# The opening loads of a mixture-of-experts and step-matrix kernel are moved into one packed flat DRAM input, with slices cut on the device side

A Trainium2 kernel in raw Bass, reviewed for correctness before it was run.

## The reference

~~~python
import numpy as np
import jax
import jax.numpy as jnp
def _softmax(x, axis=-1):
    return jax.nn.softmax(x, axis=axis)
def _gelu(x):
    return jax.nn.gelu(x, approximate=True)
def _silu(x):
    return jax.nn.silu(x)
def _sigmoid(x):
    return jax.nn.sigmoid(x)
def _layernorm(x, axis=-1, eps=1e-05):
    m = jnp.mean(x, axis=axis, keepdims=True)
    v = jnp.var(x, axis=axis, keepdims=True)
    return (x - m) / jnp.sqrt(v + eps)
def _scatter_add(tgt, idx, src, axis=0):
    return tgt.at[idx].add(src)
def _segment_sum(src, seg, n):
    return jax.ops.segment_sum(src, seg, n)
kernel_name = 'mk_cond_resid_d2_seqx_r8_de8ce0'
def setup_inputs(seed: int=0):
    np.random.seed(seed)
    _w = jnp.asarray
    def _rec_inputs():
        import jax
        import jax.numpy as jnp
        _rk = jax.random.key(seed)
        x = -0.0005207 + 1.001 * jax.random.normal(jax.random.fold_in(_rk, 1), (16, 128, 128), jnp.float32)
        _lenS = 128 - jax.random.randint(jax.random.fold_in(_rk, 7), (16,), 0, max(1, 128 // 4) + 1, jnp.int32)
        _lenS2 = 128 - jax.random.randint(jax.random.fold_in(_rk, 8), (16,), 0, max(1, 128 // 4) + 1, jnp.int32)
        fside_Bx8_0 = jax.random.uniform(jax.random.fold_in(_rk, 11), (16, 8), jnp.float32, 0.0, 0.556406)
        condB_sharedgateprob = jax.random.uniform(jax.random.fold_in(_rk, 12), (16,), jnp.float32, 0.0, 0.794948)
        itok_B_1_98 = jax.random.randint(jax.random.fold_in(_rk, 13), (16,), 1, 99, jnp.int32)
        return (x, fside_Bx8_0, condB_sharedgateprob, itok_B_1_98)
    x, fside_Bx8_0, condB_sharedgateprob, itok_B_1_98 = _rec_inputs()
    def _L0_cond_setup():
        import jax, jax.numpy as jnp
        import numpy as np
        E, B, S, D, F = (8, 2, 128, 128, 512)
        key = jax.random.key(seed)
        ks = jax.random.split(key, 9)
        sc_d = 1.0 / np.sqrt(D)
        sc_f = 1.0 / np.sqrt(F)
        hidden_states = jax.random.normal(ks[0], (B, S, D), dtype=jnp.float32)
        gating_probs = jax.nn.softmax(jax.random.normal(ks[1], (B, E), dtype=jnp.float32), axis=-1)
        shared_gate_prob = jax.nn.sigmoid(jax.random.normal(ks[2], (B, 1), dtype=jnp.float32))
        Wg = jax.random.normal(ks[3], (E, D, F), dtype=jnp.float32) * sc_d
        Wu = jax.random.normal(ks[4], (E, D, F), dtype=jnp.float32) * sc_d
        Wd = jax.random.normal(ks[5], (E, F, D), dtype=jnp.float32) * sc_f
        Sg = jax.random.normal(ks[6], (D, F), dtype=jnp.float32) * sc_d
        Su = jax.random.normal(ks[7], (D, F), dtype=jnp.float32) * sc_d
        Sd = jax.random.normal(ks[8], (F, D), dtype=jnp.float32) * sc_f
        return {'hidden_states': hidden_states, 'gating_probs': gating_probs, 'shared_gate_prob': shared_gate_prob, 'Wg': Wg, 'Wu': Wu, 'Wd': Wd, 'Sg': Sg, 'Su': Su, 'Sd': Sd}
    _L0_cond_all = _L0_cond_setup()
    _L0_cond_in = {k: v for k, v in _L0_cond_all.items() if k in ('Wg', 'Wu', 'Wd', 'Sg', 'Su', 'Sd')}
    del _L0_cond_all
    def _L1_cond_setup():
        import jax, jax.numpy as jnp
        import numpy as np
        B = 128
        D = 128
        K = 100
        key = jax.random.key(seed)
        kx, kt, ks = jax.random.split(key, 3)
        x = jax.random.normal(kx, (B, D, D), dtype=jnp.float32)
        T = jax.random.normal(kt, (K, D, D), dtype=jnp.float32)
        fwd_steps = jax.random.randint(ks, (B,), 1, K + 1, dtype=jnp.int64)
        return {'x': x, 'fwd_steps': fwd_steps, 'T': T}
    _L1_cond_all = _L1_cond_setup()
    _L1_cond_in = {k: v for k, v in _L1_cond_all.items() if k in ('T',)}
    del _L1_cond_all
    return {'x': x, 'fside_Bx8_0': fside_Bx8_0, 'condB_sharedgateprob': condB_sharedgateprob, 'itok_B_1_98': itok_B_1_98, 'L0_cond_Wg': _L0_cond_in['Wg'], 'L0_cond_Wu': _L0_cond_in['Wu'], 'L0_cond_Wd': _L0_cond_in['Wd'], 'L0_cond_Sg': _L0_cond_in['Sg'], 'L0_cond_Su': _L0_cond_in['Su'], 'L0_cond_Sd': _L0_cond_in['Sd'], 'L1_cond_T': _L1_cond_in['T']}
def reference(x, fside_Bx8_0, condB_sharedgateprob, itok_B_1_98, L0_cond_Wg, L0_cond_Wu, L0_cond_Wd, L0_cond_Sg, L0_cond_Su, L0_cond_Sd, L1_cond_T):
    import jax
    import jax.numpy as jnp
    def _L0_cond_ref(hidden_states, gating_probs, shared_gate_prob, Wg, Wu, Wd, Sg, Su, Sd):
        import jax, jax.numpy as jnp
        import numpy as np
        E, B, S, D, F = (8, 2, 128, 128, 512)
        h = hidden_states
        g = jnp.einsum('bsd,edf->ebsf', h, Wg)
        u = jnp.einsum('bsd,edf->ebsf', h, Wu)
        expert_outs = jnp.einsum('ebsf,efd->ebsd', jax.nn.silu(g) * u, Wd)
        expert_output = jnp.einsum('be,ebsd->bsd', gating_probs, expert_outs)
        shared = jnp.einsum('bsf,fd->bsd', jax.nn.silu(h @ Sg) * (h @ Su), Sd)
        sg = shared_gate_prob[:, :, None]
        return (1.0 - sg) * expert_output + sg * shared
    def _L1_cond_ref(x, fwd_steps, T):
        import jax, jax.numpy as jnp
        import numpy as np
        B = 128
        D = 128
        K = 100
        Tb = T[fwd_steps - 1]
        return jnp.einsum('bij,bjk->bik', Tb, x)
    x = x + _L0_cond_ref(x, fside_Bx8_0, condB_sharedgateprob[:, None], L0_cond_Wg, L0_cond_Wu, L0_cond_Wd, L0_cond_Sg, L0_cond_Su, L0_cond_Sd)
    x = x + _L1_cond_ref(x, itok_B_1_98, L1_cond_T)
    return x
_drawn_inputs = setup_inputs
def setup_inputs(seed=0):
    import zlib
    import numpy as np
    out = dict(_drawn_inputs(seed))
    spreads = {}
    factors = {}
    for name, (base, spread) in spreads.items():
        noise = np.random.default_rng([zlib.crc32(name.encode()), seed]).standard_normal(out[name].shape)
        drawn = base * np.exp(spread * noise) if base else spread * noise
        out[name] = jnp.asarray(drawn.astype(out[name].dtype))
    for name, factor in factors.items():
        out[name] = (out[name] * factor).astype(out[name].dtype)
    return out
~~~

## The kernel before

This version passed the check below.

~~~python
from contextlib import ExitStack
import concourse.bass as bass
from concourse import mybir
P = 128
F32 = mybir.dt.float32
F32R = mybir.dt.float32r
ALU = mybir.AluOpType
ACT = mybir.ActivationFunctionType
def moe_then_step_kernel(
    nc: bass.Bass,
    xT: bass.AP,
    side: bass.AP,
    step: bass.AP,
    W_gu0: bass.AP,
    W_gu1: bass.AP,
    W_gu: bass.AP,
    W_d0: bass.AP,
    W_all: bass.AP,
    TT: bass.AP,
    z: bass.AP,
    out: bass.AP,
):
    S, B, D = out.shape
    E = W_all.shape[0]
    NC = W_all.shape[2]
    K = TT.shape[0]
    assert S == P and D == P
    BT = 4
    NT = B // BT
    W = BT * S
    U = NT * NC
    N_LOOP = (E - 2) * U
    LATE = N_LOOP + U
    N = LATE + 2 * U
    HR = 4
    LAG = 2
    PEEL_ACT = 6
    PEEL_DVE = 5
    EARLY = 4
    assert NC == 4 and NT == 4 and E % 2 == 0
    groups = [(E - 2, t) for t in range(NT)]
    groups += [(E - 1, t) for t in range(NT - 1)] + [(E, t) for t in range(NT - 1)]
    groups += [(E - 1, NT - 1), (E, NT - 1)]
    def place(k):
        return k // U % 2, k % U // NC, k % NC
    def late_place(n):
        e, t = groups[(n - N_LOOP) // NC]
        return e % 2, t, n % NC
    with ExitStack() as ctx:
        def sb(name, shape, dt=F32):
            return ctx.enter_context(nc.sbuf_tensor(name, shape, dt))
        def sem(name):
            return ctx.enter_context(nc.semaphore(name))
        zero = sb("zero", [P, P])
        x_hi = sb("x_hi", [P, NT + 1, W], F32R)
        x_lo = sb("x_lo", [P, NT + 1, W], F32R)
        w_raw = sb("w_raw", [P, 2, NC, 3, P])
        w_hi = sb("w_hi", [P, 2, NC, 3, P], F32R)
        w_lo = sb("w_lo", [P, 2, NC, 3, P], F32R)
        silu_g = sb("silu_g", [P, 2, W])
        h_hi = sb("h_hi", [P, HR, W], F32R)
        h_lo = sb("h_lo", [P, HR, W], F32R)
        scaled = sb("scaled", [P, 2, W])
        acc = sb("acc", [P, NT, W])
        yT = sb("yT", [P, NT, W])
        yB = sb("yB", [P, NT - 1, W])
        y = sb("y", [P, B, D])
        res = sb("res", [P, B, D])
        T_plus = sb("T_plus", [P, B, P])
        ident = sb("ident", [P, P])
        side_b = sb("side_b", [P, (E + 1) * B])
        rest_b = sb("rest_b", [P, B])
        coef = sb("coef", [P, (E + 1) * B])
        silu_0 = sb("silu_0", [P, 1])
        g_bank = [ctx.enter_context(nc.psum_tensor(f"g_bank{i}", [P, W], F32)) for i in range(2)]
        u_bank = [ctx.enter_context(nc.psum_tensor(f"u_bank{i}", [P, W], F32)) for i in range(HR)]
        o_bank = [ctx.enter_context(nc.psum_tensor(f"o_bank{i}", [P, W], F32)) for i in range(2)]
        x_in = [sem(f"x_in{i}") for i in range(3)]
        wc0_in = [sem(f"wc0_in{i}") for i in range(3)]
        wd0_in = sem("wd0_in")
        w_in = [sem(f"w_in{s}") for s in range(2)]
        c_in = sem("c_in")
        T_in = sem("T_in")
        yB_done = sem("yB_done")
        z_out = sem("z_out")
        y_in = [sem(f"y_in{t}") for t in range(NT - 1)]
        late_done = sem("late_done")
        zero_done = sem("zero_done")
        ident_done = sem("ident_done")
        coef_step = sem("coef_step")
        xs_step = sem("xs_step")
        x_rounded = sem("x_rounded")
        w0_rounded = sem("w0_rounded")
        w_rounded = sem("w_rounded")
        w_ready = sem("w_ready")
        g_done = sem("g_done")
        g_read = sem("g_read")
        u_done = sem("u_done")
        h_done = sem("h_done")
        h_rounded = sem("h_rounded")
        split_done = sem("split_done")
        o_done = sem("o_done")
        scaled_done = sem("scaled_done")
        acc_done = sem("acc_done")
        T_done = sem("T_done")
        yT_done = sem("yT_done")
        y_turned = sem("y_turned")
        y_done = sem("y_done")
        r_done = sem("r_done")
        res_done = sem("res_done")
        stored = sem("stored")
        parts = [(t * BT, BT) for t in range(NT - 2)] + [((NT - 2) * BT + h, BT // 2) for h in (0, BT // 2)]
        parts += [((NT - 1) * BT + b, 1) for b in range(BT)]
        HALF = NT - 2
        SINGLE = NT
        def part_bank(i):
            b, nb = parts[i]
            return [o_bank[0], g_bank[0], g_bank[1], o_bank[0]][i] if nb > 1 else u_bank[b % BT]
        MOVED = NT - 1
        SUM = [LATE + NC * (NT + t) + LAG for t in range(MOVED)]
        SUM_BANK = [o_bank[(len(groups) - 1 - d) % 2] for d in (4, 3, 2)]
        SCALE_LAST = LATE + 2 * U - LAG
        STEP_0 = LATE + 24
        COPY_0 = LATE + 25
        Q = 32
        with nc.Block() as block:
            @block.sync
            def _(sp):
                def load_expert(slot, e):
                    sp.dma_start(w_raw[:, slot, :, :, :], W_all[e, :, :, :, :].rearrange("a p c m f -> (a p) c m f")).then_inc(w_in[slot], 16)
                def load_x(t0, t1, s):
                    sp.dma_start(acc[:, t0:t1, :], xT[t0:t1, :, :].rearrange("t p w -> p t w")).then_inc(s, 16)
                load_x(0, 1, x_in[0])
                sp.dma_start(w_raw[:, 0, 0, 0:2, :], W_gu0[:, :, :]).then_inc(wc0_in[0], 16)
                sp.dma_start(w_raw[:, 0, 1, 0:2, :], W_gu1[:, :, :]).then_inc(wc0_in[1], 16)
                sp.dma_start(w_raw[:, 0, 2:NC, 0:2, :], W_gu[:, :, :, :]).then_inc(wc0_in[2], 16)
                sp.dma_start(w_raw[:, 0, :, 2, :], W_d0[:, :, :]).then_inc(wd0_in, 16)
                load_x(1, 2, x_in[1])
                sp.dma_start(side_b[:, :], side).then_inc(c_in, 16)
                load_x(2, NT, x_in[2])
                load_expert(1, slice(0, 1))
                sp.wait_ge(split_done, EARLY)
                with sp.Fori(1, E // 2) as pair:
                    for slot in range(2):
                        sp.wait_ge(w_ready, 2 * NC * pair + NC * (slot - 1))
                        load_expert(slot, bass.ds(2 * pair + slot - 1, 1))
                with sp.Fori(0, B) as b:
                    which = sp.value_load(step[bass.ds(b, 1)].rearrange("(a n) -> a n", a=1), min_val=1, max_val=K)
                    sp.dma_start(T_plus[:, bass.ds(b, 1), :], TT[bass.ds(which - 1, 1), :, :].rearrange("n j i -> j n i")).then_inc(T_in, 16)
                sp.wait_ge(w_ready, NC * (E - 1))
                load_expert(0, slice(E - 1, E))
                for t in range(MOVED):
                    sp.wait_ge(yB_done, t + 1)
                    sp.dma_start(z[t, :, :, :].rearrange("b p f -> p b f"),
                                 yB[:, t, :].rearrange("p (b f) -> p b f", b=BT)).then_inc(z_out, 16)
                    sp.wait_ge(z_out, 16 * (t + 1))
                    for q in range(P // Q):
                        sp.dma_start(y[q * Q:(q + 1) * Q, t * BT:(t + 1) * BT, :].rearrange("p b (i c) -> p (b i) c", c=Q),
                                     z[t, :, :, q * Q:(q + 1) * Q].rearrange("b (i p) c -> p (b i) c", p=Q)).then_inc(y_in[t], 16)
                def store(first, last):
                    b0, b1 = parts[first][0], parts[last][0] + parts[last][1]
                    sp.dma_start(out[:, b0:b1, :], res[:, b0:b1, :]).then_inc(stored, 16)
                sp.wait_ge(res_done, 1)
                store(0, 0)
                sp.wait_ge(late_done, 1)
                store(1, 1)
                sp.wait_ge(late_done, 2)
                store(HALF, HALF)
                sp.wait_ge(res_done, 2)
                store(HALF + 1, HALF + 1)
                sp.wait_ge(res_done, 3)
                store(SINGLE, SINGLE)
                sp.wait_ge(late_done, 3)
                sp.wait_ge(res_done, 4)
                store(SINGLE + 1, SINGLE + 2)
            @block.gpsimd
            def _(pool):
                nc.gpsimd.memset(ident[:, :], 0.0).then_inc(ident_done, 1)
                pool.wait_ge(ident_done, 1)
                nc.gpsimd.affine_select(out=ident[:, :], in_=ident[:, :], compare_op=ALU.not_equal, fill=1.0, base=0,
                                        pattern=[[-1, P]], channel_multiplier=1).then_inc(ident_done, 1)
                def low_part(slot, c, m):
                    return nc.gpsimd.tensor_tensor(w_lo[:, slot, c, m, :], w_raw[:, slot, c, m, :],
                                                   w_hi[:, slot, c, m, :].bitcast(F32), ALU.subtract)
                def split_chunk(slot, c, count):
                    nc.gpsimd.tensor_copy(w_hi[:, slot, c, :, :], w_raw[:, slot, c, :, :]).then_inc(w_rounded, 1)
                    pool.wait_ge(w_rounded, count + 1)
                    low_part(slot, c, slice(0, 3)).then_inc(w_ready, 1)
                pool.wait_ge(w0_rounded, 2)
                low_part(0, 0, slice(0, 2)).then_inc(w_ready, 1)
                pool.wait_ge(split_done, EARLY - 1)
                low_part(0, 3, slice(0, 2)).then_inc(w_ready, 1)
                for half in range(2):
                    pool.wait_ge(w0_rounded, 4 + half)
                    low_part(0, slice(2 * half, 2 * half + 2), 2).then_inc(w_ready, 1)
                def split_x(t):
                    pool.wait_ge(x_rounded, t + 1)
                    nc.gpsimd.tensor_tensor(x_lo[:, t, :], acc[:, t, :], x_hi[:, t, :].bitcast(F32),
                                            ALU.subtract).then_inc(acc_done, 1)
                split_x(1)
                pool.wait_ge(c_in, 16)
                share_b = side_b[:, E * B:(E + 1) * B]
                nc.gpsimd.tensor_scalar(rest_b[:, :], share_b, -1.0, 1.0, ALU.mult, ALU.add).then_inc(coef_step, 1)
                nc.gpsimd.tensor_copy(coef[:, E * B:(E + 1) * B], share_b).then_inc(coef_step, 1)
                pool.wait_ge(coef_step, 2)
                nc.gpsimd.tensor_tensor(coef[:, 0:E * B].rearrange("p (e b) -> p e b", b=B),
                                        side_b[:, 0:E * B].rearrange("p (e b) -> p e b", b=B),
                                        rest_b[:, :].unsqueeze(1).to_broadcast([P, E, B]), ALU.mult).then_inc(coef_step, 1)
                for t in range(2, NT):
                    split_x(t)
                share = coef[:, E * B + B - BT:E * B + B].unsqueeze(2).to_broadcast([P, BT, S])
                nc.gpsimd.tensor_tensor(yT[:, NT - 1, :].rearrange("p (b s) -> p b s", b=BT),
                                        acc[:, NT - 1, :].rearrange("p (b s) -> p b s", b=BT), share, ALU.mult).then_inc(xs_step, 1)
                pool.wait_ge(xs_step, 1)
                nc.gpsimd.tensor_copy(x_hi[:, NT, :], yT[:, NT - 1, :]).then_inc(xs_step, 1)
                pool.wait_ge(xs_step, 2)
                nc.gpsimd.tensor_tensor(x_lo[:, NT, :], yT[:, NT - 1, :], x_hi[:, NT, :].bitcast(F32), ALU.subtract).then_inc(xs_step, 1)
                def add_group(group, t):
                    pool.wait_ge(acc_done, group + NT - 1)
                    pool.wait_ge(scaled_done, group + 1)
                    nc.gpsimd.tensor_tensor(acc[:, t, :], acc[:, t, :], scaled[:, t % 2, :], ALU.add).then_inc(acc_done, 1)
                def add_and_split(e, par, t):
                    slot = (par + 1) % 2
                    if t == 0:
                        pool.wait_ge(w_in[slot], 8 * e + 16)
                    add_group(NT * (e + par) + t, t)
                    if t < 2:
                        for c in (2 * t, 2 * t + 1):
                            split_chunk(slot, c, NC * (e + par) + c)
                with pool.Fori(0, E - 2, 2) as e:
                    for par in range(2):
                        for t in range(NT):
                            add_and_split(e, par, t)
                for t in range(NT):
                    add_and_split(E - 2, 0, t)
                for t in range(NT - 1):
                    add_and_split(E - 2, 1, t)
                def add_unit(t):
                    tile = slice(t * BT, (t + 1) * BT)
                    nc.gpsimd.tensor_tensor(T_plus[:, tile, :], T_plus[:, tile, :],
                                            ident[:, :].unsqueeze(1).to_broadcast([P, BT, P]), ALU.add).then_inc(T_done, 1)
                pool.wait_ge(T_in, 16 * B)
                for t in range(NT):
                    add_unit(t)
                add_group(E * NT - 1, NT - 1)
            @block.scalar
            def _(act):
                def silu(n, k):
                    act.wait_ge(g_done, n + 1)
                    nc.scalar.activation(silu_g[:, k % 2, :], g_bank[k % 2][:, :], ACT.Silu).then_inc(g_read, 1)
                def round_h(n, k):
                    act.wait_ge(h_done, n + 1)
                    nc.scalar.activation(h_hi[:, k % HR, :], u_bank[k % HR][:, :], ACT.Copy).then_inc(h_rounded, 1)
                def copy_y(i):
                    b, nb = parts[i]
                    act.wait_ge(y_turned, i - SINGLE + 1)
                    nc.scalar.activation(y[:, b:b + nb, :], part_bank(i)[:, 0:nb * D].rearrange("p (b d) -> p b d", b=nb),
                                         ACT.Copy).then_inc(y_done, 1)
                def round_x(t):
                    act.wait_ge(x_in[min(t, 2)], 16)
                    nc.scalar.activation(x_hi[:, t, :], acc[:, t, :], ACT.Copy).then_inc(x_rounded, 1)
                def round_w0(c, m):
                    nc.scalar.activation(w_hi[:, 0, c, m, :], w_raw[:, 0, c, m, :], ACT.Copy).then_inc(w0_rounded, 1)
                act.wait_ge(zero_done, 1)
                nc.scalar.activation(silu_0[:, :], zero[:, 0:1], ACT.Silu)
                act.wait_ge(wc0_in[0], 16)
                for m in range(2):
                    round_w0(0, m)
                act.wait_ge(wc0_in[1], 16)
                round_w0(1, slice(0, 2))
                silu(0, 0)
                act.wait_ge(wd0_in, 16)
                round_w0(slice(0, 2), 2)
                silu(1, 1)
                round_h(0, 0)
                round_w0(slice(2, NC), 2)
                round_x(1)
                for n in range(2, PEEL_ACT):
                    silu(n, n)
                    round_h(n - 1, n - 1)
                    if n >= PEEL_ACT - 2:
                        round_x(NT - PEEL_ACT + n)
                with act.Fori(0, N - U, U) as n0:
                    for k in range(PEEL_ACT, U + PEEL_ACT):
                        silu(n0 + k, k)
                        round_h(n0 + k - 1, k - 1)
                for n in range(N - U + PEEL_ACT, N + 1):
                    if n < N:
                        silu(n, n)
                    round_h(n - 1, n - 1)
                def copy_late(i):
                    b, nb = parts[i]
                    act.wait_ge(r_done, i + 1)
                    nc.scalar.activation(res[:, b:b + nb, :], part_bank(i)[:, 0:nb * D].rearrange("p (b d) -> p b d", b=nb),
                                         ACT.Copy).then_inc(late_done, 1)
                copy_late(1)
                copy_late(HALF)
                for i in range(SINGLE, len(parts)):
                    copy_y(i)
                copy_late(SINGLE + 1)
                copy_late(SINGLE + 3)
                act.wait_ge(late_done, 4)
                act.dma_start(out[:, B - 1:B, :], res[:, B - 1:B, :]).then_inc(stored, 16)
            @block.vector
            def _(dve):
                def make_h(n, k):
                    dve.wait_ge(g_read, n + 1)
                    dve.wait_ge(u_done, n + 1)
                    nc.vector.tensor_tensor(u_bank[k % HR][:, :], u_bank[k % HR][:, :], silu_g[:, k % 2, :],
                                            ALU.mult).then_inc(h_done, 1)
                def split_h(n, k):
                    dve.wait_ge(h_rounded, n + 1)
                    nc.vector.tensor_tensor(h_lo[:, k % HR, :], u_bank[k % HR][:, :], h_hi[:, k % HR, :].bitcast(F32),
                                            ALU.subtract).then_inc(split_done, 1)
                def scale_group(m, t, done, bank):
                    dve.wait_ge(o_done, done)
                    dve.wait_ge(acc_done, m + NT - 2)
                    nc.vector.tensor_tensor(scaled[:, t % 2, :].rearrange("p (b s) -> p b s", b=BT),
                                            bank[:, :].rearrange("p (b s) -> p b s", b=BT),
                                            coef[:, bass.ds(m * BT, BT)].unsqueeze(2).to_broadcast([P, BT, S]),
                                            ALU.mult).then_inc(scaled_done, 1)
                def add_shared(b):
                    t, j = divmod(b, BT)
                    s = slice(j * S, (j + 1) * S)
                    nc.vector.scalar_tensor_tensor(out=yT[:, t, s], in0=SUM_BANK[t][:, s], scalar=coef[:, E * B + b:E * B + b + 1],
                                                   in1=acc[:, t, s], op0=ALU.mult, op1=ALU.add).then_inc(yT_done, 1)
                def copy_result(i):
                    b, nb = parts[i]
                    dve.wait_ge(r_done, i + 1)
                    nc.vector.tensor_copy(res[:, b:b + nb, :], part_bank(i)[:, 0:nb * D].rearrange("p (b d) -> p b d", b=nb))\
                        .then_inc(res_done, 1)
                nc.vector.memset(zero[:, :], 0.0).then_inc(zero_done, 1)
                dve.wait_ge(x_in[0], 16)
                nc.vector.tensor_copy(x_hi[:, 0, :], acc[:, 0, :]).then_inc(x_rounded, 1)
                dve.wait_ge(x_rounded, 1)
                nc.vector.tensor_tensor(x_lo[:, 0, :], acc[:, 0, :], x_hi[:, 0, :].bitcast(F32), ALU.subtract).then_inc(split_done, 1)
                dve.wait_ge(w0_rounded, 3)
                nc.vector.tensor_tensor(w_lo[:, 0, 1, 0:2, :], w_raw[:, 0, 1, 0:2, :], w_hi[:, 0, 1, 0:2, :].bitcast(F32),
                                        ALU.subtract).then_inc(split_done, 1)
                dve.wait_ge(wc0_in[2], 16)
                nc.vector.tensor_copy(w_hi[:, 0, 2:NC, 0:2, :], w_raw[:, 0, 2:NC, 0:2, :]).then_inc(split_done, 1)
                dve.wait_ge(split_done, EARLY - 1)
                nc.vector.tensor_tensor(w_lo[:, 0, 2, 0:2, :], w_raw[:, 0, 2, 0:2, :], w_hi[:, 0, 2, 0:2, :].bitcast(F32),
                                        ALU.subtract).then_inc(split_done, 1)
                make_h(0, 0)
                make_h(1, 1)
                split_h(0, 0)
                for n in range(2, PEEL_DVE):
                    make_h(n, n)
                    split_h(n - 1, n - 1)
                with dve.Fori(0, (E - 1) * NT, NT) as m0:
                    for k in range(PEEL_DVE, U + PEEL_DVE):
                        if k == NC + LAG:
                            dve.wait_ge(coef_step, 3)
                        if k in range(NC + LAG, U + PEEL_DVE, NC):
                            t = (k - NC - LAG) // NC
                            scale_group(m0 + t, t, m0 + t + 1, o_bank[t % 2])
                        make_h(m0 * NC + k, k)
                        split_h(m0 * NC + k - 1, k - 1)
                for n in range(LATE + PEEL_DVE, N + 1):
                    if n in range(LATE + NC + LAG, SUM[0], NC):
                        t = (n - LATE - NC - LAG) // NC
                        scale_group((E - 1) * NT + t, t, (E - 1) * NT + t + 1, o_bank[t % 2])
                    if n == SCALE_LAST:
                        scale_group(E * NT - 1, NT - 1, (E + 1) * NT - 1, o_bank[0])
                    if n in SUM:
                        t = SUM.index(n)
                        dve.wait_ge(o_done, E * NT + t)
                        dve.wait_ge(acc_done, E * NT + t)
                        for j in range(BT):
                            add_shared(t * BT + j)
                    if n - 1 in SUM:
                        t = SUM.index(n - 1)
                        dve.wait_ge(yT_done, BT * (t + 1))
                        nc.vector.transpose(yB[:, t, :], yT[:, t, :]).then_inc(yB_done, 1)
                    if n == COPY_0:
                        copy_result(0)
                    if n < N:
                        make_h(n, n)
                    split_h(n - 1, n - 1)
                dve.wait_ge(o_done, (E + 1) * NT)
                dve.wait_ge(acc_done, NT - 1 + E * NT)
                for half in range(2):
                    s = slice(half * 2 * S, (half + 1) * 2 * S)
                    nc.vector.tensor_tensor(yT[:, NT - 1, s], o_bank[1][:, s], acc[:, NT - 1, s], ALU.add).then_inc(yT_done, 1)
                for i in (HALF + 1, SINGLE, SINGLE + 2):
                    copy_result(i)
            @block.tensor
            def _(pe):
                def product(bank, w, x_h, x_l, start, stop):
                    nc.tensor.matmul(bank, w_hi[:, w[0], w[1], w[2], :], x_h, start=start, stop=False)
                    nc.tensor.matmul(bank, w_hi[:, w[0], w[1], w[2], :], x_l, start=False, stop=False)
                    return nc.tensor.matmul(bank, w_lo[:, w[0], w[1], w[2], :], x_h, start=False, stop=stop)
                def project_g(n, k, at):
                    slot, t, c = at
                    pe.wait_ge(g_read, n - 1)
                    product(g_bank[k % 2][:, :], (slot, c, 0), x_hi[:, t, :], x_lo[:, t, :],
                            True, True).then_inc(g_done, 1)
                def project_u(n, k, at, scaled_x=False):
                    slot, t, c = at
                    xt = NT if scaled_x else t
                    if k >= LAG:
                        pe.wait_ge(split_done, EARLY + n + 1 - HR)
                    product(u_bank[k % HR][:, :], (slot, c, 1), x_hi[:, xt, :], x_lo[:, xt, :],
                            True, True).then_inc(u_done, 1)
                def project_down(n, k, at):
                    w = (at[0], at[2], 2)
                    c, slot = k % NC, k % HR
                    bank = o_bank[k // NC % 2]
                    pe.wait_ge(h_rounded, n + 1)
                    nc.tensor.matmul(bank[:, :], w_hi[:, w[0], w[1], w[2], :], h_hi[:, slot, :], start=c == 0, stop=False)
                    nc.tensor.matmul(bank[:, :], w_lo[:, w[0], w[1], w[2], :], h_hi[:, slot, :], start=False, stop=False)
                    pe.wait_ge(split_done, EARLY + n + 1)
                    last = nc.tensor.matmul(bank[:, :], w_hi[:, w[0], w[1], w[2], :], h_lo[:, slot, :],
                                            start=False, stop=c == NC - 1)
                    if c == NC - 1:
                        last.then_inc(o_done, 1)
                def turn_y(i):
                    b, nb = parts[i]
                    pe.wait_ge(yT_done, MOVED * BT + (b - MOVED * BT) // 2 + 1)
                    for j in range(nb):
                        t, s = (b + j) // BT, ((b + j) % BT) * S
                        last = nc.tensor.transpose(part_bank(i)[:, j * D:(j + 1) * D], yT[:, t, s:s + S], ident[:, :])
                    last.then_inc(y_turned, 1)
                def step_b(i, j):
                    b, nb = parts[i]
                    last = nc.tensor.matmul(part_bank(i)[:, j * D:(j + 1) * D], T_plus[:, b + j, :], y[:, b + j, :],
                                            start=True, stop=True)
                    if j == nb - 1:
                        last.then_inc(r_done, 1)
                def wait_step(i):
                    pe.wait_ge(T_done, parts[i][0] // BT + 1)
                    t = parts[i][0] // BT
                    if t < MOVED:
                        pe.wait_ge(y_in[t], 64)
                    else:
                        pe.wait_ge(y_done, i - SINGLE + 1)
                def step_y(i):
                    wait_step(i)
                    for j in range(parts[i][1]):
                        step_b(i, j)
                def warm_up(n):
                    for _ in range(n):
                        nc.tensor.matmul(o_bank[1][:, 0:P], nought, nought, start=True, stop=True)
                nought = nc.const_aps.tensor(0.0, (P, P), F32)
                warm_up(8)
                def opening(x_part, w_part, start, stop):
                    for bank, m in ((g_bank[0], 0), (u_bank[0], 1)):
                        last = nc.tensor.matmul(bank[:, :], w_part[:, 0, 0, m, :], x_part[:, 0, :], start=start, stop=stop)
                        if stop:
                            last.then_inc(u_done if m else g_done, 1)
                pe.wait_ge(x_rounded, 1)
                for bank, m in ((g_bank[0], 0), (u_bank[0], 1)):
                    pe.wait_ge(w0_rounded, m + 1)
                    nc.tensor.matmul(bank[:, :], w_hi[:, 0, 0, m, :], x_hi[:, 0, :], start=True, stop=False)
                pe.wait_ge(split_done, 1)
                opening(x_lo, w_hi, False, False)
                pe.wait_ge(w_ready, 1)
                opening(x_hi, w_lo, False, True)
                pe.wait_ge(w0_rounded, 3)
                nc.tensor.matmul(g_bank[1][:, :], w_hi[:, 0, 1, 0, :], x_hi[:, 0, :], start=True, stop=False)
                nc.tensor.matmul(g_bank[1][:, :], w_hi[:, 0, 1, 0, :], x_lo[:, 0, :], start=False, stop=False)
                pe.wait_ge(split_done, 2)
                nc.tensor.matmul(g_bank[1][:, :], w_lo[:, 0, 1, 0, :], x_hi[:, 0, :], start=False, stop=True).then_inc(g_done, 1)
                project_u(1, 1, place(1))
                with pe.Fori(0, E - 2, 2) as e:
                    for k in range(LAG, 2 * U + LAG):
                        if k == LAG:
                            pe.wait_ge(split_done, EARLY)
                        if k == LAG + 1:
                            pe.wait_ge(w_ready, 2)
                        if k % U == 0:
                            pe.wait_ge(w_ready, NC * (e + k // U + 1))
                        if k in range(NC, U, NC):
                            pe.wait_ge(acc_done, k // NC)
                        project_g(e * U + k, k, place(k))
                        project_u(e * U + k, k, place(k))
                        if k == LAG:
                            pe.wait_ge(w_ready, 3)
                        if k == LAG + 2:
                            pe.wait_ge(w_ready, NC)
                        project_down(e * U + k - LAG, k - LAG, place(k - LAG))
                for n in range(N_LOOP + LAG, N):
                    if n == LATE:
                        pe.wait_ge(w_ready, NC * E)
                    if n in range(LATE + NC * (NT - 1), LATE + NC * NT):
                        pe.wait_ge(w_ready, NC * E + n % NC + 1)
                    if n == STEP_0:
                        pe.wait_ge(yT_done, 2 * BT)
                        step_y(0)
                    project_g(n, n, late_place(n))
                    if n == N - NC:
                        pe.wait_ge(xs_step, 3)
                    project_u(n, n, late_place(n), n >= N - NC)
                    if n == STEP_0 + LAG:
                        pe.wait_ge(res_done, 1)
                    if n == N - 1:
                        pe.wait_ge(yT_done, MOVED * BT)
                    for d in {N - 2: [], N - 1: [N - 4, N - 3]}.get(n, [n - LAG]):
                        project_down(d, d, late_place(d))
                pe.wait_ge(g_read, N - 1)
                step_y(1)
                project_down(N - 2, N - 2, late_place(N - 2))
                project_down(N - 1, N - 1, late_place(N - 1))
                pe.wait_ge(g_read, N)
                step_y(HALF)
                pe.wait_ge(scaled_done, E * NT)
                step_b(HALF + 1, 0)
                turn_y(SINGLE)
                turn_y(SINGLE + 1)
                step_b(HALF + 1, 1)
                turn_y(SINGLE + 2)
                turn_y(SINGLE + 3)
                for j in range(BT):
                    step_y(SINGLE + j)
        nc.sync.wait_ge(stored, 16 * 7)
def kernel(**inputs):
    import numpy as _np
    import concourse.bacc as _bacc
    from concourse import mybir as _mybir
    from concourse.bass_utils import run_bass_kernel_spmd as _run
    P_, NC_ = 128, 4
    x = _np.asarray(inputs["x"])
    B_, S_, D_ = x.shape
    def pack(gate, up, down):
        e = gate.shape[0]
        g = gate.reshape(e, P_, NC_, P_)
        u = up.reshape(e, P_, NC_, P_)
        d = down.reshape(e, NC_, P_, P_).transpose(0, 2, 1, 3)
        return _np.stack([g, u, d], axis=3)
    routed = pack(*[_np.asarray(inputs[f"L0_cond_W{k}"]) for k in "gud"])
    shared = pack(*[_np.asarray(inputs[f"L0_cond_S{k}"])[None] for k in "gud"])
    side = _np.concatenate([_np.asarray(inputs["fside_Bx8_0"]).T.reshape(-1), _np.asarray(inputs["condB_sharedgateprob"])])
    laid = {
        "xT": x.transpose(2, 0, 1).reshape(D_, 4, -1).transpose(1, 0, 2),
        "side": _np.tile(side[None, :], (P_, 1)),
        "step": _np.asarray(inputs["itok_B_1_98"]),
        "W_gu0": routed[0, :, 0, 0:2],
        "W_gu1": routed[0, :, 1, 0:2],
        "W_gu": routed[0, :, 2:, 0:2],
        "W_d0": routed[0, :, :, 2],
        "W_all": _np.concatenate([routed[1:], shared], axis=0),
        "TT": _np.asarray(inputs["L1_cond_T"]).transpose(0, 2, 1),
    }
    nc = _bacc.Bacc("TRN2", target_bir_lowering=False, num_devices=1)
    arrays, args = {}, []
    for name in laid:
        a = _np.ascontiguousarray(laid[name])
        arrays[f"in_{name}"] = a
        args.append(nc.dram_tensor(f"in_{name}", a.shape, _mybir.dt.from_np(a.dtype), kind="ExternalInput").ap())
    args.append(nc.dram_tensor("turned_y", (3, 4, P_, P_), _mybir.dt.float32, kind="Internal").ap())
    args.append(nc.dram_tensor("out_y", (S_, B_, D_), _mybir.dt.float32, kind="ExternalOutput").ap())
    moe_then_step_kernel(nc, *args)
    r = _run(nc, [arrays], core_ids=[0])
    return _np.ascontiguousarray(_np.asarray(r.results[0]["out_y"]).transpose(1, 0, 2))
~~~

## The change

The first token tiles, expert 0's weights and the gating factors arrive through a single one-dimensional input called `front`, laid out in the order in which the sync engine loads them. A table `sizes` gives the floats per partition of each piece. `front_part` cuts out a piece and views it as 128 rows, so every opening DMA reads one contiguous range of HBM and six separate inputs disappear. The on-chip destinations, semaphores and compute schedule stay as they were.

~~~diff
--- before.py
+++ after.py
@@ -7,15 +7,10 @@
 ALU = mybir.AluOpType
 ACT = mybir.ActivationFunctionType
 def moe_then_step_kernel(
     nc: bass.Bass,
-    xT: bass.AP,
-    side: bass.AP,
+    front: bass.AP,
     step: bass.AP,
-    W_gu0: bass.AP,
-    W_gu1: bass.AP,
-    W_gu: bass.AP,
-    W_d0: bass.AP,
     W_all: bass.AP,
     TT: bass.AP,
     z: bass.AP,
     out: bass.AP,
@@ -37,8 +32,13 @@
     PEEL_ACT = 6
     PEEL_DVE = 5
     EARLY = 4
     assert NC == 4 and NT == 4 and E % 2 == 0
+    sizes = {"x0": W, "c0": 2 * P, "c1": 2 * P, "c23": 4 * P, "d": NC * P, "x1": W, "side": (E + 1) * B, "x23": 2 * W}
+    def front_part(name):
+        names = list(sizes)
+        at = P * sum(sizes[m] for m in names[:names.index(name)])
+        return front[at:at + P * sizes[name]].rearrange("(p f) -> p f", p=P)
     groups = [(E - 2, t) for t in range(NT)]
     groups += [(E - 1, t) for t in range(NT - 1)] + [(E, t) for t in range(NT - 1)]
     groups += [(E - 1, NT - 1), (E, NT - 1)]
     def place(k):
@@ -127,18 +127,16 @@
             @block.sync
             def _(sp):
                 def load_expert(slot, e):
                     sp.dma_start(w_raw[:, slot, :, :, :], W_all[e, :, :, :, :].rearrange("a p c m f -> (a p) c m f")).then_inc(w_in[slot], 16)
-                def load_x(t0, t1, s):
-                    sp.dma_start(acc[:, t0:t1, :], xT[t0:t1, :, :].rearrange("t p w -> p t w")).then_inc(s, 16)
-                load_x(0, 1, x_in[0])
-                sp.dma_start(w_raw[:, 0, 0, 0:2, :], W_gu0[:, :, :]).then_inc(wc0_in[0], 16)
-                sp.dma_start(w_raw[:, 0, 1, 0:2, :], W_gu1[:, :, :]).then_inc(wc0_in[1], 16)
-                sp.dma_start(w_raw[:, 0, 2:NC, 0:2, :], W_gu[:, :, :, :]).then_inc(wc0_in[2], 16)
-                sp.dma_start(w_raw[:, 0, :, 2, :], W_d0[:, :, :]).then_inc(wd0_in, 16)
-                load_x(1, 2, x_in[1])
-                sp.dma_start(side_b[:, :], side).then_inc(c_in, 16)
-                load_x(2, NT, x_in[2])
+                sp.dma_start(acc[:, 0, :], front_part("x0")).then_inc(x_in[0], 16)
+                sp.dma_start(w_raw[:, 0, 0, 0:2, :], front_part("c0").rearrange("p (m f) -> p m f", m=2)).then_inc(wc0_in[0], 16)
+                sp.dma_start(w_raw[:, 0, 1, 0:2, :], front_part("c1").rearrange("p (m f) -> p m f", m=2)).then_inc(wc0_in[1], 16)
+                sp.dma_start(w_raw[:, 0, 2:NC, 0:2, :], front_part("c23").rearrange("p (c m f) -> p c m f", c=2, m=2)).then_inc(wc0_in[2], 16)
+                sp.dma_start(w_raw[:, 0, :, 2, :], front_part("d").rearrange("p (c f) -> p c f", c=NC)).then_inc(wd0_in, 16)
+                sp.dma_start(acc[:, 1, :], front_part("x1")).then_inc(x_in[1], 16)
+                sp.dma_start(side_b[:, :], front_part("side")).then_inc(c_in, 16)
+                sp.dma_start(acc[:, 2:NT, :], front_part("x23").rearrange("p (t w) -> p t w", t=2)).then_inc(x_in[2], 16)
                 load_expert(1, slice(0, 1))
                 sp.wait_ge(split_done, EARLY)
                 with sp.Fori(1, E // 2) as pair:
                     for slot in range(2):
@@ -530,16 +528,14 @@
         return _np.stack([g, u, d], axis=3)
     routed = pack(*[_np.asarray(inputs[f"L0_cond_W{k}"]) for k in "gud"])
     shared = pack(*[_np.asarray(inputs[f"L0_cond_S{k}"])[None] for k in "gud"])
     side = _np.concatenate([_np.asarray(inputs["fside_Bx8_0"]).T.reshape(-1), _np.asarray(inputs["condB_sharedgateprob"])])
+    xT = x.transpose(2, 0, 1).reshape(D_, 4, -1)
+    front = [xT[:, 0], routed[0, :, 0, 0:2], routed[0, :, 1, 0:2], routed[0, :, 2:, 0:2], routed[0, :, :, 2], xT[:, 1],
+             _np.tile(side[None, :], (P_, 1)), xT[:, 2:]]
     laid = {
-        "xT": x.transpose(2, 0, 1).reshape(D_, 4, -1).transpose(1, 0, 2),
-        "side": _np.tile(side[None, :], (P_, 1)),
+        "front": _np.concatenate([a.reshape(-1) for a in front]),
         "step": _np.asarray(inputs["itok_B_1_98"]),
-        "W_gu0": routed[0, :, 0, 0:2],
-        "W_gu1": routed[0, :, 1, 0:2],
-        "W_gu": routed[0, :, 2:, 0:2],
-        "W_d0": routed[0, :, :, 2],
         "W_all": _np.concatenate([routed[1:], shared], axis=0),
         "TT": _np.asarray(inputs["L1_cond_T"]).transpose(0, 2, 1),
     }
     nc = _bacc.Bacc("TRN2", target_bir_lowering=False, num_devices=1)
~~~

## The check

The check is the build for the chip, then a run in the instruction-level simulator with its race detector on. The run must end, and the outputs must be finite and agree with the reference within bounds. The ways it can end:

A. it passes
B. a data race: two accesses to the same memory (SBUF, PSUM or DRAM) that nothing orders, a PSUM bank conflict among them
C. a semaphore race: a wait that different increments can meet, or an increment or clear that is not ordered with a wait and can change what the wait sees
D. deadlock or hang: instructions wait on each other for ever, whether the build finds the cycle, the simulator stops, or the run times out
E. NaN or inf turns up in an output or on the way
F. wrong values: finite, but they differ from the reference by more than the check allows
G. a read of memory that was never written or still holds another tile's data, or an access out of bounds
H. the build refuses the kernel: no space, an operand or instruction that the hardware rules do not allow, or a check of the builder such as low-precision accumulation
I. the chip stops the program with an error

## The review, before the run

The change touches only DRAM sources and the host packing. The main risk is therefore a wrong offset, order or layout. After that come AP shape errors, then ordering.

**Offsets and order.** `E = W_all.shape[0]` is 7 remaining routed experts plus the shared one, which gives 8. With B=16, W=512 and NC=4, `sizes` holds 512, 256, 256, 512, 512, 512, 144 and 1024 floats per partition.

The host list, per partition, is as follows:
- `xT[:, 0]` is 512.
- `routed[0, :, 0, 0:2]` is 2·128 = 256, and chunk 1 is the same.
- `routed[0, :, 2:, 0:2]` is 2·2·128 = 512.
- `routed[0, :, :, 2]` is 4·128 = 512.
- `xT[:, 1]` is 512.
- The tiled side row is 8·16 + 16 = 144.
- `xT[:, 2:]` is 2·512 = 1024.

Sizes and order agree entry by entry. The total is 3728·128 = 477184 elements, so the last slice ends exactly at the tensor's end. The expression `(E + 1) * B` is the likeliest to be wrong, because `W_all` omits routed expert 0. It is right because the shared expert fills that place.

**Inner layout.** Every packed array has the partition as its first axis. `a.reshape(-1)` flattens in C order even for the strided views, so `"(p f) -> p f"` recovers the rows.
- `"p (c m f) -> p c m f"` with c=2, m=2 matches the `(P, 2, 2, P)` host array and the destination `w_raw[:, 0, 2:NC, 0:2, :]`.
- The down piece splits as c=4, matching `w_raw[:, 0, :, 2, :]`.
- `x23` is `(p, t, w)`, matching `acc[:, 2:NT, :]`.
- The old `xT` was tile-major and rearranged on load. The new host `xT` omits that last transpose, and the loads omit the matching rearrange, so both sides moved together.

**Shapes and builder.** `acc[:, 0, :]` and `front_part("x0")` are both [128, 512], and `side_b` and its source are both [128, 144]. Slicing a one-dimensional DRAM AP and splitting it by rearrange is already done for `step[bass.ds(b, 1)]`. All dtypes are float32, so no cast is asked of the sync queue. `sizes` and `front_part` come after W, NC, E and B are set and before use. No later line uses `xT`, `side`, `W_gu*` or `W_d0` as a kernel argument.

**Argument order.** `laid` gives front, step, W_all, TT, then `turned_y` and `out_y`. The signature is `front, step, W_all, TT, z, out`. These match.

**Semaphores.** There are still eight DMAs, each adding 16 to the same semaphore as before: `x_in[0..2]`, `wc0_in[0..2]`, `wd0_in` and `c_in`. The waits are unchanged:
- `round_x` waits on `x_in[min(t, 2)]`.
- DVE waits on `x_in[0]` and `wc0_in[2]`.
- ACT waits on `wc0_in[0]`, `wc0_in[1]` and `wd0_in`.
- Pool waits on `c_in`.

No semaphore is shared by two opening loads, so a changed arrival order cannot satisfy a wait early.

**Races.** `front` is only read, so its concurrent DMAs cannot conflict. The SBUF byte ranges written are the same as before: `acc` tile 0, tile 1 and tiles 2 to 3, disjoint parts of `w_raw` slot 0, and `side_b`. The slot-0 reload is still behind `w_ready` in the pair loop. Since `pool.wait_ge(w_in[slot], 8 * e + 16)` counts only `load_expert` increments, its count is untouched.

**Uninitialised reads.** All of `acc`, `side_b` and the twelve matrices of `w_raw` slot 0 are still filled: four chunks of g and u by c0, c1 and c23, and four of d.

**Numerics, PSUM and deadlock.** The compute instructions, banks and waits are untouched, and they passed before.

The place that deserves the least trust is the hand-kept agreement between `sizes` and the host list `front`. Nothing asserts it, and a slip could give finite wrong values. Checked piece by piece, it holds.

Chances: A 94%, B 1%, C 0.5%, D 0.5%, E 0.5%, F 1.5%, G 0.5%, H 1%, I 0.5%.

Forecast: A

## The result

The version passed the check. It also gave the right result on a Trainium2 chip.

## Why

The kernel holds because the change swaps only the source of eight DMAs. What the device cuts out of `front` is what the host put there, and no ordering in the kernel rests on where the bytes came from.

**Offsets.** `front_part` starts a piece at `P * sum(...)` of the pieces before it. With W=512, P=128, NC=4, B=16 and E=8 the starts are:

| piece | start | length |
|---|---|---|
| x0 | 0 | 65536 |
| c0 | 65536 | 32768 |
| c1 | 98304 | 32768 |
| c23 | 131072 | 65536 |
| d | 196608 | 65536 |
| x1 | 262144 | 65536 |
| side | 327680 | 18432 |
| x23 | 346112 | 131072 |

The last piece ends at 477184, which is the length of the host array. The host list has the same eight pieces in the same order. Exchanging c0 and c1 in that list would leave every offset and shape valid and feed expert 0 the wrong weights: finite wrong values (not run).

**The size of side.** `"side": (E + 1) * B` gives 144 floats because `W_all` holds seven routed experts and the shared one, so E is 8. Writing `E * B` would give a [128, 128] source for the [128, 144] tile `side_b`, and x23 would start 2048 elements too early (not run).

**Inner order.** `routed[0, :, 2:, 0:2]` has axes partition, chunk, matrix, column, and the load reads `"p (c m f) -> p c m f"`. Both c and m are 2, so exchanging them would keep the shape and swap chunk 2's up projection with chunk 3's gate (not run). The new host `xT` has the partition first, and the loads no longer rearrange `"t p w -> p t w"`. Dropping only one of the two would have broken the layout.

**Arrival order.** The eight loads complete on separate semaphores: three `x_in`, three `wc0_in`, `wd0_in` and `c_in`. An early arrival cannot meet a wait meant for another load. The shared counter `x_rounded` is also safe. VectorE makes its first increment after `x_in[0]`. ScalarE's `round_x(1)` stands after `silu(0, 0)`, which waits on `g_done`, and TensorE makes that only after `pe.wait_ge(x_rounded, 1)`. Tile 1 landing before tile 0 therefore changes nothing.

**Reuse of w_raw slot 0.** For `pair` = 1 and `slot` = 0 the sync engine waits for `w_ready` 4, the four `low_part` calls of GpSimd on expert 0. VectorE's reads of chunks 1 to 3 are covered by `sp.wait_ge(split_done, EARLY)`, whose first four increments come from VectorE's split of x tile 0 and its three operations on slot 0. ScalarE's roundings come before these through `w0_rounded`: GpSimd waits for 2, 4 and 5, and VectorE for 3. None of these lines changed.

**Reading front.** Nothing writes `front`, so overlapping loads from it cannot race. The destinations are the byte ranges written before.

The evidence does not settle whether the packing made the opening faster, since no times are shown. No run with an altered piece is shown either, so the slips above are worked out from the code.

## On a chip

A simulator pass leaves open the real arrival order of the eight loads, since by the Trainium skill's page "DMA: Bandwidth & Descriptors" completion is not FIFO per issuing engine; the code answers this with one semaphore per load. That this version is right on a chip rests on the result, which reports a correct run on Trainium2.

## The review in hindsight

The forecast of A was right. The step that decided it was the piece-by-piece comparison of `sizes` with the host list, closed by "The total is 3728·128 = 477184 elements, so the last slice ends exactly at the tensor's end." Together with the check of the inner axes it removed the likeliest failure, finite wrong values. Tracing E to 8 through the shared expert settled the one size that looked doubtful.

One line is right but does not show its chain. "The slot-0 reload is still behind `w_ready` in the pair loop" names a counter that GpSimd raises, while VectorE also reads slot 0. `sp.wait_ge(split_done, EARLY)` in front of the loop covers those reads directly. The fourth `w_ready` comes after them too: GpSimd waits for `w0_rounded` 5, and ScalarE makes that increment after `round_h(0, 0)`, which waits for `h_done` from VectorE's `make_h(0, 0)`, issued after the opening splits.

The review also argued arrival order only from separate load semaphores. It did not follow the shared counter `x_rounded`, which both VectorE and ScalarE raise. The chain through `g_done` makes it safe. Neither omission changed the forecast.

## What to carry to other kernels

When several inputs are packed into one flat buffer, write out each piece's start and length on both sides and check that the last one ends at the buffer's end. Then compare the inner axis order by name, above all where two axes or two pieces have equal sizes, because no shape check can catch an exchange there. When only DMA sources change, confirm that destinations, semaphores and increments are the same, and follow any counter that two engines raise to see that arrival order cannot alter its meaning.
